# A change to a kernel

A Trainium2 kernel in raw Bass. Each change is traced through the code before it is run; then its result is given, and at the end why.

## The inputs

The reference program's inputs, by name, type and shape:

~~~text
x: float32 [2, 1024, 256]
ctx_768: float32 [2, 154, 192]
mask_BxS2_bf1: bool [2, 154]
g_xattn: float32 [4]
g_ffn: float32 [4]
L0_xattn_Wq: float32 [256, 256]
L0_xattn_Wk: float32 [192, 256]
L0_xattn_Wv: float32 [192, 256]
L0_xattn_Wo: float32 [256, 256]
L0_ffn_cn_w1: float32 [256, 256]
L0_ffn_cn_b1: float32 [256]
L0_ffn_cn_w2: float32 [256, 128]
L0_ffn_cn_b2: float32 [128]
L0_ffn_cn_w3: float32 [128, 64]
L0_ffn_cn_b3: float32 [64]
L0_ffn_cn_w4: float32 [64, 1]
L0_ffn_cn_b4: float32 [1]
L0_ffn_gc_w1: float32 [256, 128]
L0_ffn_gc_b1: float32 [128]
L0_ffn_gc_w2: float32 [128, 64]
L0_ffn_gc_b2: float32 [64]
L0_ffn_gc_w3: float32 [64, 1]
L0_ffn_gc_b3: float32 [1]
L0_ffn_adaptive_range: float32 [1]
L1_xattn_Wq: float32 [256, 512]
L1_xattn_Wk: float32 [192, 512]
L1_xattn_Wv: float32 [192, 512]
L1_xattn_Wout: float32 [512, 256]
L1_xattn_bout: float32 [256]
L1_ffn_w1: float32 [1024, 256]
L1_ffn_b1: float32 [1024]
L1_ffn_w2: float32 [256, 1024]
L1_ffn_b2: float32 [256]
L2_xattn_wq: float32 [256, 256]
L2_xattn_bq: float32 [256]
L2_xattn_wk: float32 [192, 256]
L2_xattn_bk: float32 [256]
L2_xattn_wv: float32 [192, 256]
L2_xattn_bv: float32 [256]
L2_xattn_wo: float32 [256, 256]
L2_xattn_bo: float32 [256]
L2_ffn_Wr: float32 [256, 8]
L2_ffn_br: float32 [8]
L2_ffn_W1: float32 [8, 256, 512]
L2_ffn_b1: float32 [8, 512]
L2_ffn_W2: float32 [8, 512, 256]
L2_ffn_b2: float32 [8, 256]
L3_xattn_Wq: float32 [256, 256]
L3_xattn_bq: float32 [256]
L3_xattn_Wk: float32 [192, 256]
L3_xattn_bk: float32 [256]
L3_xattn_Wv: float32 [192, 256]
L3_xattn_bv: float32 [256]
L3_xattn_Wo: float32 [256, 256]
L3_xattn_bo: float32 [256]
L3_xattn_ln_gamma: float32 [256]
L3_xattn_ln_beta: float32 [256]
L3_ffn_router_w: float32 [256, 16]
L3_ffn_router_b: float32 [16]
L3_ffn_w_gate: float32 [16, 256, 352]
L3_ffn_w_up: float32 [16, 256, 352]
L3_ffn_w_down: float32 [16, 352, 256]
L3_ffn_sw_gate: float32 [256, 352]
L3_ffn_sw_up: float32 [256, 352]
L3_ffn_sw_down: float32 [352, 256]
~~~

## The kernel

This version passes the check below. Parts that the changes do not touch are left out, as marked.

~~~python
import concourse.bass as bass
from concourse import mybir
from contextlib import ExitStack
F32 = mybir.dt.float32
BF16 = mybir.dt.bfloat16
U32 = mybir.dt.uint32
U8 = mybir.dt.uint8
ALU = mybir.AluOpType
ACT = mybir.ActivationFunctionType
AX = mybir.AxisListType
RMAX = bass.bass_isa.ReduceOp.max
P = 128
B, S, D = 2, 1024, 256
T = B * S
NT = T // P
CH = 512
NC = T // CH
TPC = CH // P
CPB = NC // B
DK = D // P
M, CD = 154, 192
MR = M - P
ROUND = 12582912.0
PHASES = 8
HEADS = {0: (16, 16), 1: (8, 64), 2: (16, 16), 3: (16, 16)}
E2, H2 = 8, 512
NTL = (2 * T + E2 * (P - 1)) // P
E3, F3 = 16, 352
CAP = 320
# ... lines 30 to 33 left out
    def __init__(self, banks, filled, read):
        self.banks, self.filled, self.read, self.order, self.emptied = banks, filled, read, {}, 0
    def take(self, pe, *key):
        i = len(self.order)
        assert key not in self.order, key
        self.order[key] = i
        if i >= len(self.banks):
            pe.wait_ge(self.read, i - len(self.banks) + 1)
        return self.banks[i % len(self.banks)]
    def n(self, *key):
        return self.order[key] + 1
    def get(self, eng, *key):
        assert self.order[key] == self.emptied, (key, self.order[key], self.emptied)
        self.emptied += 1
        eng.wait_ge(self.filled, self.order[key] + 1)
        return self.banks[self.order[key] % len(self.banks)]
class Steps:
    def __init__(self, eng, sem):
        self.eng, self.sem, self.count = eng, sem, 0
    def did(self, ins):
        self.count += 1
        ins.then_inc(self.sem, 1)
        return self.count
    def wait(self, count=None):
        self.eng.wait_ge(self.sem, self.count if count is None else count)
class Arena:
    def __init__(self, tensor, words):
        self.t, self.words, self.at = tensor, words, 0
    def reset(self):
        self.at = 0
# ... lines 64 to 78 left out
def bc(ap, shape):
    return ap.broadcast_to(shape)
def build(nc, A, out):
    ctx = ExitStack()
    with ctx:
        def sb(name, shape, dt=F32):
            return ctx.enter_context(nc.sbuf_tensor(name, shape, dt))
        def sem(name):
            return ctx.enter_context(nc.semaphore(name))
        banks = [ctx.enter_context(nc.psum_tensor(f"bank{i}", [P, 512], F32)) for i in range(8)]
        RA = Ring(banks[0:2], sem("a_bank_filled"), sem("a_bank_read"))
        RB = Ring(banks[2:5], sem("b_bank_filled"), sem("b_bank_read"))
        RC = Ring(banks[5:8], sem("c_bank_filled"), sem("c_bank_read"))
        RP = Ring(banks[0:4], sem("p_bank_filled"), sem("p_bank_read"))
        RQ = Ring(banks[4:8], sem("q_bank_filled"), sem("q_bank_read"))
        X = sb("X", [P, NT, D])
# ... lines 95 to 98 left out
        before = sb("before", [P, P], BF16)
# ... lines 100 to 119 left out
        WA = 4864
        warena = [Arena(sb(f"weights{i}", [P, WA]), WA) for i in range(2)]
        SA = 35500
        scratch = Arena(sb("scratch", [P, SA]), SA)
# ... lines 124 to 147 left out
        dve_st = sem("dve_steps")
# ... lines 149 to 173 left out
        XB = {2: 1, 3: 2, 4: 3, 6: 4}
# ... lines 175 to 183 left out
        EWN = 4
# ... lines 185 to 187 left out
        NXT = 6
# ... lines 189 to 191 left out
        NIN = 2 * B + 2
        ph = []
        loads = []
        def col(ap, n):
            return ap.rearrange("(m p) -> p m", p=P)
        def row(ap, n):
            return bc(ap.rearrange("(o n) -> o n", o=1), (P, n))
        def kin(ap):
            return ap.rearrange("(k p) n -> p k n", p=P)
        def ctxw(w, dst):
            return [(dst[:, 0, :], w[0:P, :]), (dst[0:CD - P, 1, :], w[P:CD, :])]
        for L in range(4):
            H, hd = HEADS[L]
            HD = H * hd
# ... lines 206 to 219 left out
            v["Wo"] = w.take((MT, D))
            ld += ctxw(A[pre + nm["Wk"]], v["Wk"])
            ld += ctxw(A[pre + nm["Wv"]], v["Wv"])
            ld.append((v["Wq"], kin(A[pre + nm["Wq"]])))
            if L == 2:
                v["bq"], v["bk"], v["bv"], v["bo"] = w.take((DK,)), w.take((DK,)), w.take((HD,)), w.take((D,))
                ld += [(v["bq"], col(A[pre + "bq"], DK)), (v["bk"], col(A[pre + "bk"], DK)),
                       (v["bv"], row(A[pre + "bv"], HD)), (v["bo"], row(A[pre + "bo"], D))]
            if L == 1:
                v["bo"] = w.take((D,))
                ld.append((v["bo"], row(A[pre + "bout"], D)))
            if L == 3:
                for k, s in (("bq", "bq"), ("bk", "bk"), ("bv", "bv"), ("bo", "bo"), ("lg", "ln_gamma"), ("lb", "ln_beta")):
                    v[k] = w.take((D,))
                    ld.append((v[k], row(A[pre + s], D)))
            if L == 0:
                v["m8"] = w.take((B * M,), U8)
                ld.append((v["m8"], bc(A["mask_BxS2_bf1"].rearrange("(o b) k -> o (b k)", o=1), (P, B * M))))
                v["m01"] = w.take((B * M,))
            ld.append((v["Wo"], A[pre + nm["Wo"]].rearrange("(k p) n -> p k n", p=P)))
            v["Y"] = scratch.take((NT, D))
            v["yT"] = scratch.take((DK, CH))
            v["V"] = scratch.take((B, H, v["vw"]))
            v["Vr"] = scratch.take((B, G, 4, v["vw"]))
            v["PT"] = scratch.take((2, 5, CH))
            if hd == 64:
                v["mx"] = scratch.take((NT, H))
                v["negm"] = scratch.take((NC, CH), BF16)
            if hd == 16:
                v["mx"] = scratch.take((NT, 4, 4))
                v["mxd"] = scratch.take((CH,))
                v["negm"] = scratch.take((NC, CH), BF16)
                v["negh"] = scratch.take((CH,), BF16)
                v["QT"] = scratch.take((NC, MT, CH))
                v["Kz"] = scratch.take((MT, B, 2, M))
                v["Kr"] = scratch.take((MT, B, 2, 4, 32))
                v["av"] = scratch.take((2, CH))
                v["O"] = scratch.take((TPC, HD))
                v["oT"] = scratch.take((MT, CH))
                v["rden"] = scratch.take((2, 4 * TPC))
            else:
                v["QT"] = scratch.take((MT, T))
                v["Kz"] = scratch.take((MT * B, hpm, M))
                v["Kr"] = scratch.take((MT * B, hpm, 32))
                v["KTs"] = scratch.take((MT, B * M))
                v["O"] = scratch.take((2, TPC, HD))
                v["rden"] = scratch.take((2, 16))
            if L == 0:
                ctxN = scratch.take((2 * B, CD))
                for k in ("val", "oh", "inv", "mp"):
                    v[k] = scratch.take((B * M,))
                v["any"] = scratch.take((2 * B,))
                v["cf"] = scratch.take((2 * B,))
                v["ctmp"] = scratch.take((2, B * M))
                v["ctxK"] = scratch.take((2, B * M))
                v["ctxV"] = scratch.take((2, B * M))
            v["gbo"] = scratch.take((D,))
            if L == 3:
                v["ss"] = scratch.take((NT + 4,))
                v["rs"] = scratch.take((NT + 4,))
                v["Kp"] = scratch.take((4, D))
                v["Qn"] = [v["Kp"], scratch.take((TPC, D))]
                v["gb"] = v["lb"]
                v["junk"] = scratch.take((D,))
            ph.append(v)
            loads.append(ld)
            w = warena[1]
            w.reset()
            scratch.reset()
            pre = f"L{L}_ffn_"
            v = dict()
            ld = []
            v["Y"] = scratch.take((NT, D))
            if L != 1:
                v["yT"] = scratch.take((DK, T))
            if L == 0:
                v["w1"], v["w2"], v["w3"], v["w4"] = w.take((DK, 256)), w.take((DK, 128)), w.take((64,)), w.take((1,))
                v["b1"], v["b2"], v["b3"], v["b4"] = w.take((DK,)), w.take((1,)), w.take((1,)), w.take((1,))
                v["g1"], v["g2"], v["g3"] = w.take((DK, 128)), w.take((64,)), w.take((1,))
                v["gb1"], v["gb2"], v["gb3"], v["ar"] = w.take((1,)), w.take((1,)), w.take((1,)), w.take((1,))
                o1 = lambda a: a.rearrange("(p o) -> p o", o=1)
                ld += [(v["g1"], kin(A[pre + "gc_w1"])), (v["g2"], A[pre + "gc_w2"]), (v["g3"][0:64], A[pre + "gc_w3"]),
                       (v["gb1"], o1(A[pre + "gc_b1"])), (v["gb2"][0:64], o1(A[pre + "gc_b2"])),
                       (v["gb3"], bc(o1(A[pre + "gc_b3"]), (P, 1))),
                       (v["w1"], kin(A[pre + "cn_w1"])), (v["w2"], kin(A[pre + "cn_w2"])),
                       (v["w3"], A[pre + "cn_w3"]), (v["w4"][0:64], A[pre + "cn_w4"]),
                       (v["b1"], col(A[pre + "cn_b1"], DK)), (v["b2"], o1(A[pre + "cn_b2"])),
                       (v["b3"][0:64], o1(A[pre + "cn_b3"])), (v["b4"], bc(o1(A[pre + "cn_b4"]), (P, 1))),
                       (v["ar"], bc(o1(A[pre + "adaptive_range"]), (P, 1)))]
                v["w4r"], v["g3r"] = scratch.take((P,)), scratch.take((P,))
                v["yS"] = scratch.take((DK, T))
                v["h1"] = scratch.take((DK, T))
                v["h2"] = scratch.take((T,))
                v["h3"] = scratch.take((T,))
                v["th"] = scratch.take((NC, CH))
                v["tmp"] = scratch.take((2, CH))
                v["msum"] = scratch.take((DK, NC))
                v["mean"] = scratch.take((DK, B))
                v["gh1"], v["gh2"], v["gt"] = scratch.take((B,)), scratch.take((B,)), scratch.take((B,))
                v["al"], v["be"] = scratch.take((1,)), scratch.take((B,))
                v["hb"] = scratch.take((2,))
            if L == 1:
                v["w1"], v["w2"] = w.take((FT1, D)), w.take((DK, F1))
                v["b1"] = w.take((FT1,))
                v["b2"] = w.take((D,))
                v["sw1"], v["iw1"] = w.take((FT1,)), w.take((FT1,))
                v["sw2"], v["iw2"] = w.take((DK,)), w.take((DK,))
                ld += [(v["w1"], A[pre + "w1"].rearrange("(f p) d -> p f d", p=P)),
                       (v["w2"], A[pre + "w2"].rearrange("(k p) f -> p k f", p=P)),
                       (v["b1"], col(A[pre + "b1"], FT1)), (v["b2"], row(A[pre + "b2"], D))]
                v["xi"] = scratch.take((NT, D), BF16)
                v["xT"] = scratch.take((DK, T), BF16)
                v["hi"] = scratch.t[:, 0:FT1 * T // 2].bitcast(BF16).rearrange("p (f t) -> p f t", f=FT1)
                assert scratch.at == FT1 * T // 2
                v["wi1"] = scratch.take((FT1, D), BF16)
                v["wi2"] = scratch.take((DK, F1), BF16)
                v["w1T"] = scratch.take((DK, F1), BF16)
                v["w2T"] = scratch.take((FT1, D), BF16)
                v["h"] = scratch.take((FT1, T))
                v["diag"] = scratch.take((DK, P))
                v["sw2r"] = scratch.take((D,))
                v["rowS"], v["rowT"], v["rowB"], v["rowI"] = (scratch.take((D,)) for _ in range(4))
                v["m"] = scratch.take((64,))
                v["sc"] = scratch.take((16,))
                v["sb1"], v["ib1"], v["bq1"] = scratch.take((FT1,)), scratch.take((FT1,)), scratch.take((FT1,))
                v["dn"] = scratch.take((2, 2, D))
                v["rnd"] = scratch.take((1,))
            if L >= 2:
                E = E2 if L == 2 else E3
                v["Wr"], v["br"] = w.take((DK, E)), w.take((E,))
                ld += [(v["Wr"], kin(A[pre + ("Wr" if L == 2 else "router_w")])),
                       (v["br"], row(A[pre + ("br" if L == 2 else "router_b")], E))]
                v["lg"], v["G"], v["oh"], v["pre"] = (scratch.take((NT, E)) for _ in range(4))
                v["oh2"] = scratch.take((NT, E))
                v["top"] = scratch.take((NT, 8))
                v["idx"] = scratch.take((NT, 8), U32)
                v["idf"] = scratch.take((NT, 8))
                v["r"] = scratch.take((12, NT))
                v["GT"] = scratch.take((T,))
            if L == 2:
                v["b1"], v["b2"] = w.take((E2 * H2,)), w.take((D,))
                ld += [(v["b1"], row(A[pre + "b1"].rearrange("e h -> (e h)"), E2 * H2)), (v["b2"][0:E2], A[pre + "b2"])]
                v["ohb"] = scratch.take((NT, E), BF16)
                v["ohs"] = scratch.take((NT + 1, E), BF16)
                v["W1"] = scratch.take((DK, E2 * H2))
                v["W2"] = scratch.take((H2 // P, E2 * D))
                v["xe"] = scratch.take((NXT, D))
                v["xeT"] = scratch.take((2, DK * P))
                v["h"] = scratch.take((2, H2))
                v["hT"] = scratch.take((2, H2 // P, P))
                v["ye"] = scratch.take((3, D))
                v["cnt"], v["til"], v["base"] = scratch.take((E,)), scratch.take((E,)), scratch.take((E,))
                v["cmp"] = scratch.take((NTL, E - 1))
                v["etf"], v["et"] = scratch.take((NTL,)), scratch.take((NTL,), U32)
                v["pk"], v["wk"] = scratch.take((NT, 2)), scratch.take((NT, 2))
                v["sidx"] = scratch.take((2 * NT,), U32)
                v["gidx"] = v["sidx"]
                v["yk"] = v["yT"].rearrange("p k (t d) -> p (k t) d", d=D)
            if L == 3:
                v["ohb"] = scratch.take((NT, E), BF16)
                v["ohs"] = scratch.take((NT + 1, E), BF16)
                v["Wg"] = scratch.take((3, DK, F3))
                v["Wu"] = scratch.take((3, DK, F3))
                v["Wd"] = scratch.take((3, 3, D))
                v["sg"] = scratch.take((4, CH))
                v["hT"] = scratch.take((2 * 3, CH))
                v["xe"] = scratch.take((3, 3, D))
                v["xeT"] = scratch.take((2 * DK, CAP))
                v["ye"] = scratch.take((3, 3, D))
                v["dump"], v["slot"], v["row"] = scratch.take((NT, 2)), scratch.take((NT, 2)), scratch.take((NT, 2))
                v["pk"], v["wk"] = scratch.take((NT, 2)), scratch.take((NT, 2))
                v["sidx"], v["gidx"] = scratch.take((2 * NT,), U32), scratch.take((2 * NT,), U32)
                v["yk"] = scratch.take((NT, D))
            ph.append(v)
            loads.append(ld)
        NPH = PHASES
        x_slots = nc.dram_tensor("x_slots", (E3 * CAP + 2 * T, D), F32, kind="Internal").ap()
        y_slots = nc.dram_tensor("y_slots", (E3 * CAP, D), F32, kind="Internal").ap()
        SHARED = ((0, 1), (2, 3))
        LA = {0: 0, 2: 1, 3: 2}
        def lnorm(p, c):
            return NC * p + c + 1
        ATT = [("front", 0), ("front", 1), ("back", 0), ("front", 2), ("tail", 0), ("back", 1),
               ("front", 3), ("tail", 1), ("back", 2), ("tail", 2), ("back", 3), ("tail", 3)]
        def steps16(L):
            has_max = L < 3
            if has_max:
                o = [("keys", 0), ("values", 0, 0), ("yT", 0), ("proj", 0), ("values", 0, 1)]
                o += [("max", 0, i, m) for m in range(2) for i in range(TPC)]
                o += [("negm", 0), ("rest", 0), ("yT", 1), ("proj", 1)]
            else:
                o = [("keys", 0), ("yT", 0), ("proj", 0), ("unit keys", 0), ("keys turned", 0), ("yT", 1), ("proj", 1),
                     ("unit", 0), ("turn", 0), ("unit", 1), ("turn", 1), ("values", 0, 0), ("values", 0, 1), ("rest", 0)]
            halves = [(i, m) for i in range(TPC) for m in range(2)]
            share = [halves[0:2], halves[2:5], halves[5:8], []]
            for c in range(NC):
                ahead = c + 2 < NC
                for g in range(4):
                    n = 4 * c + g
                    top = [("max", c + 1, *h) for h in share[g]] if has_max and c + 1 < NC else []
                    o += [("scores", c, g)] + top[0:1] + [("rem", c, g)]
                    if g == 2 and c:
                        o.append(("turn back", c - 1))
                    if g == 3 and has_max and c + 1 < NC:
                        o.append(("negm", c + 1))
                    if n:
                        o.append(("av", *divmod(n - 1, 4)))
                    o += top[1:2]
                    if g == 0 and ahead:
                        o.append(("yT", c + 2))
                    if n > 1:
                        o.append(("norm", *divmod(n - 2, 4)))
                    if g == 1 and ahead:
                        o.append(("proj", c + 2))
                    if g == 2 and ahead:
                        o.append(("unit", c + 2))
                    if g == 3 and ahead:
                        o.append(("turn", c + 2))
                    if g == 3 and c:
                        o.append(("tail", c - 1))
                    o += top[2:3]
            o += [("av", NC - 1, 3), ("norm", NC - 1, 2), ("norm", NC - 1, 3), ("turn back", NC - 1)]
            return o + [("tail", NC - 1)]
        def head(g, r):
            return 8 * (g // 2) + 2 * r + g % 2
        def shared_order(half):
            a, b = SHARED[half]
            return [("up", a), ("up", b), ("down", a), ("down", b)]
        def tile_steps():
            o = [("in", 0), ("in", 1)]
            for i in range(NTL + 2):
                o += [("up", i), ("in", i + 2), ("turn", i - 1), ("down", i - 2)]
            return [x for n, x in enumerate(o) if 0 <= x[1] < NTL and x not in o[:n]]
        block = ctx.enter_context(nc.Block())
        @block.tensor
        def _(pe):
            def transpose_y(p, v, c, ring=RA):
                pe.wait_ge(ln_y, lnorm(p, c))
                for d in range(DK):
                    bk = ring.take(pe, p, "yT", c, d)
                    for i in range(TPC):
                        last = pe.transpose(bk[:, i * P:(i + 1) * P], v["Y"][:, TPC * c + i, d * P:(d + 1) * P], ident[:])
                    last.then_inc(ring.filled, 1)
            def context_transposed(p):
                pe.wait_ge(consts, 1)
                pe.wait_ge(in_loaded, 16 * NIN)
                for b in range(B):
                    bk = RP.take(pe, p, "ctx", b)
                    pe.transpose(bk[:, 0:P], ctxN[:, b, 0:P], ident[:])
                    pe.transpose(bk[:, P:M], ctxN[0:MR, B + b, 0:P], ident[0:MR, 0:MR])
                    pe.transpose(bk[0:CD - P, 160:160 + P], ctxN[:, b, P:CD], ident[:])
                    pe.transpose(bk[0:CD - P, 160 + P:160 + M], ctxN[0:MR, B + b, P:CD],
                                 ident[0:MR, 0:MR]).then_inc(RP.filled, 1)
            def keys(p, v, ring=RB, cx=ctxT):
                for m in range(v["MT"]):
                    bk = ring.take(pe, p, "k", m)
                    pe.matmul(bk[:, 0:B * M], v["Wk"][:, 0, m * P:(m + 1) * P], cx[:, 0, :], start=True, stop=False)
                    pe.matmul(bk[:, 0:B * M], v["Wk"][0:CD - P, 1, m * P:(m + 1) * P], cx[0:CD - P, 1, :],
                              start=False, stop=True).then_inc(ring.filled, 1)
            def ctx_rows(p, v, kind, w, ring=RB, cx=ctxT, of=range(B), kept=None):
                HD = v["HD"]
                for b in of:
                    for s, (k0, kn) in enumerate(((0, P), (P, MR))):
                        bk = ring.take(pe, p, kind, b, s)
                        o = b * M + k0
                        pe.matmul(bk[0:kn, 0:HD], cx[:, 0, o:o + kn], w[:, 0, :], start=True, stop=False)
                        last = pe.matmul(bk[0:kn, 0:HD], cx[0:CD - P, 1, o:o + kn], w[0:CD - P, 1, :],
                                         start=False, stop=True)
                        if kept is not None:
                            last = pe.matmul(bk[0:kn, HD:HD + 1], kept[0:1, o:o + kn], ones[0:1, 0:1], start=True, stop=True)
                        last.then_inc(ring.filled, 1)
            def project(p, v, c, ring=RA, yT=None):
                for m in range(v["MT"]):
                    bk = ring.take(pe, p, "q", c, m)
                    for k in range(DK):
                        last = pe.matmul(bk[:], v["Wq"][:, k, m * P:(m + 1) * P], v["yT"][:, k, :],
                                         start=k == 0, stop=k == DK - 1)
                    last.then_inc(ring.filled, 1)
            def maxima_transposed(p, v, c, key):
                H = v["H"]
                pe.wait_ge(RB.read, RB.n(p, "mxs", c, *key))
                bk = RB.take(pe, p, "mx", c)
                for i in range(TPC):
                    last = pe.transpose(bk[0:H, i * P:(i + 1) * P], v["mx"][:, TPC * c + i, :], ident[:])
                last.then_inc(RB.filled, 1)
            def output(p, v, c, rows, ring=RB):
                for q in range(2):
                    bk = ring.take(pe, p, "out", c, q)
                    for i in range(2):
                        tt = 2 * q + i
                        for m, o in enumerate(rows):
                            last = pe.matmul(bk[:, i * D:(i + 1) * D], o[:, tt * P:(tt + 1) * P],
                                             v["Wo"][:, m, :], start=m == 0, stop=m == len(rows) - 1)
                    last.then_inc(ring.filled, 1)
            def attention16(p, L):
                v = ph[p]
                MT, G, has_max = v["MT"], v["G"], L < 3
                pe.wait_ge(w_loaded[p], 16 * len(loads[p]))
                kx, vx, kept = ctxT, ctxT, None
                if L == 0:
                    context_transposed(p)
                    kx, vx, kept = v["ctxK"], v["ctxV"], v["mp"]
                    pe.wait_ge(ck_made, 1)
                for what, c, *i in steps16(L):
                    b, s = c // CPB, c % 2
                    if what == "keys":
                        if has_max:
                            keys(p, v, RQ, kx)
                        else:
                            ctx_rows(p, v, "kp", v["Wk"], RQ)
                    elif what == "values":
                        ctx_rows(p, v, "v", v["Wv"], RQ, vx, i, kept)
                    elif what == "keys turned":
                        pe.wait_ge(kn_made, 1)
                        for m in range(MT):
                            bk = RQ.take(pe, p, "k", m)
                            for n in range(B):
                                pe.transpose(bk[:, n * M:n * M + P], v["Kp"][:, 2 * n, m * P:(m + 1) * P], ident[:])
                                last = pe.transpose(bk[:, n * M + P:(n + 1) * M], v["Kp"][0:MR, 2 * n + 1, m * P:(m + 1) * P],
                                                    ident[0:MR, 0:MR])
                            last.then_inc(RQ.filled, 1)
                    elif what == "yT":
                        transpose_y(p, v, c, RP)
                    elif what == "proj":
                        pe.wait_ge(RP.read, RP.n(p, "yT", c, DK - 1))
                        if has_max:
                            project(p, v, c, RP)
                            continue
                        for q in range(2):
                            bk = RQ.take(pe, p, "qp", c, q)
                            for j in range(2):
                                tt = 2 * q + j
                                for k in range(DK):
                                    last = pe.matmul(bk[:, j * D:(j + 1) * D], v["yT"][:, k, tt * P:(tt + 1) * P],
                                                     v["Wq"][:, k, :], start=k == 0, stop=k == DK - 1)
                            last.then_inc(RQ.filled, 1)
                    elif what == "turn" and not has_max:
                        pe.wait_ge(qn_made, c + 1)
                        for m in range(MT):
                            bk = RP.take(pe, p, "q", c, m)
                            for j in range(TPC):
                                last = pe.transpose(bk[:, j * P:(j + 1) * P], v["Qn"][s][:, j, m * P:(m + 1) * P], ident[:])
                            last.then_inc(RP.filled, 1)
                    elif what == "max":
                        t, m = i
                        if t == 0 and m == 0:
                            pe.wait_ge(RP.read, RP.n(p, "q", c, MT - 1))
                            if c == 0:
                                pe.wait_ge(kz16_made, MT * (LA[L] + 1))
                        for r in range(4):
                            rows = slice(32 * r, 32 * (r + 1))
                            bk = RQ.take(pe, p, "mxs", c, t, m, r)
                            pe.matmul(bk[:, 0:2 * M], v["QT"][rows, c, m, t * P:(t + 1) * P],
                                      v["Kz"][rows, m, b, :, :].rearrange("p e k -> p (e k)"), start=True, stop=True)\
                              .then_inc(RQ.filled, 1)
                    elif what == "negm":
                        pe.wait_ge(mxd_made, NC * LA[L] + c + 1)
                        bk = RQ.take(pe, p, "mx", c)
                        for t in range(TPC):
                            last = pe.transpose(bk[:, t * P:(t + 1) * P], v["mxd"][:, t * P:(t + 1) * P], ident[:])
                        last.then_inc(RQ.filled, 1)
                    elif what == "scores":
                        g = i[0]
                        m, e = divmod(g, 2)
                        if g == 0 and c == 0:
                            pe.wait_ge(kz16_made, MT * (LA[L] + 1))
                            pe.wait_ge(sel_made, 1)
                        if g == 0:
                            pe.wait_ge(RP.read, RP.n(p, "q", c, MT - 1))
                            if has_max:
                                pe.wait_ge(neg_made, NC * LA[L] + c + 1)
                        bks = []
                        for r in range(4):
                            rows = slice(32 * r, 32 * (r + 1))
                            bks.append(RP.take(pe, p, "s", c, g, r))
                            last = pe.matmul(bks[r][:], v["Kz"][rows, m, b, e, 0:P], v["QT"][rows, c, m, :],
                                             start=True, stop=not has_max)
                            if not has_max:
                                last.then_inc(RP.filled, 1)
                        if has_max:
                            for r in range(4):
                                rows = slice(32 * r, 32 * (r + 1))
                                pe.matmul(bks[r][:], selx[rows, g, :], v["negm"][rows, c, :], start=False, stop=True)\
                                  .then_inc(RP.filled, 1)
                    elif what == "rem":
                        g = i[0]
                        m, e = divmod(g, 2)
                        if g == 0 and c == 0:
                            pe.wait_ge(kr16_made, LA[L] + 1)
                        bk = RP.take(pe, p, "s", c, g, 4)
                        if has_max:
                            pe.matmul(bk[:], selxr[:, g, :, :].rearrange("p j k -> p (j k)"), v["negm"][:, c, :],
                                      start=True, stop=False)
                        pe.matmul(bk[:], v["Kr"][:, m, b, e, :, :].rearrange("p j k -> p (j k)"), v["QT"][:, c, m, :],
                                  start=not has_max, stop=True).then_inc(RP.filled, 1)
                    elif what == "av":
                        g = i[0]
                        if c == 0 and g == 0:
                            pe.wait_ge(v_made, 4 * (L + 1))
                        slot = (c * G + g) % 2
                        pe.wait_ge(RP.read, RP.n(p, "s", c, g, 4))
                        bk = RP.take(pe, p, "av", c, g)
                        for r in range(4):
                            pe.matmul(bk[32 * r:32 * (r + 1), :], v["V"][:, b, head(g, r), :],
                                      v["PT"][:, slot, r, :], start=True, stop=False)
                        pe.matmul(bk[:], v["Vr"][:, b, g, :, :].rearrange("p j d -> p (j d)"), v["PT"][:, slot, 4, :],
                                  start=False, stop=True).then_inc(RP.filled, 1)
                    elif what == "norm":
                        g = i[0]
                        pe.wait_ge(RP.read, RP.n(p, "av", c, g))
                        bk = RQ.take(pe, p, "norm", c, g)
                        for j in range(TPC):
                            last = pe.transpose(bk[:, j * P:(j + 1) * P], v["av"][:, g % 2, j * P:(j + 1) * P], ident[:])
                        last.then_inc(RQ.filled, 1)
                    elif what == "turn back":
                        pe.wait_ge(RQ.read, RQ.n(p, "norm", c, G - 1))
                        for m in range(MT):
                            bk = RP.take(pe, p, "oT", c, m)
                            for j in range(TPC):
                                last = pe.transpose(bk[:, j * P:(j + 1) * P], v["O"][:, j, m * P:(m + 1) * P], ident[:])
                            last.then_inc(RP.filled, 1)
                    elif what == "tail":
                        pe.wait_ge(RP.read, RP.n(p, "oT", c, MT - 1))
                        output(p, v, c, [v["oT"][:, m, :] for m in range(MT)], RQ)
            def attention(p, L):
# ... lines 645 to 647 left out
                def queries(c):
                    transpose_y(p, v, c)
                    pe.wait_ge(RA.read, RA.n(p, "yT", c, DK - 1))
                    project(p, v, c)
# ... lines 652 to 654 left out
                for what, c in ATT:
# ... lines 656 to 669 left out
                    elif what == "back":
# ... lines 671 to 674 left out
                        for g in range(G + 1):
                            if g < G:
                                for j in range(4):
                                    h = 4 * g + j
                                    bk = RC.take(pe, p, "s", c, g, j)
                                    pe.matmul(bk[:], v["Kz"][:, (h // hpm) * B + b, h % hpm, 0:P], v["QT"][:, h // hpm, cs],
                                              start=True, stop=False)
                                    if g == 0 and j == 0:
                                        pe.wait_ge(RB.read, RB.n(p, "mx", c))
                                    pe.matmul(bk[:], sel[:, h, :], v["negm"][:, c, :], start=False, stop=True)\
# ... lines 685 to 832 left out
            def route(p, L):
                v = ph[p]
                E = E2 if L == 2 else E3
# ... lines 836 to 852 left out
            def places(p, v, E, layer):
                pe.wait_ge(oh_made, layer - 1)
                bk = RB.take(pe, p, "pos")
                for t in range(NT):
                    last = pe.matmul(bk[:, t * E:(t + 1) * E], before[:], v["ohb"][:, t, :], start=True, stop=t == 0)
                    if t:
                        last = pe.matmul(bk[:, t * E:(t + 1) * E], onesb[:], v["ohs"][:, t, :], start=False, stop=True)
                if layer == 2:
                    last = pe.matmul(bk[:, NT * E:(NT + 1) * E], onesb[:], v["ohs"][:, NT, :], start=True, stop=True)
                last.then_inc(RB.filled, 1)
            def tiled_experts(p):
                v = ph[p]
                E = E2
# ... lines 866 to 917 left out
                def gate_up(s, key, moving, n):
                    for m in range(3):
                        fn = F3T[m]
                        for ring, w, name in ((RA, v["Wg"], "gate"), (RB, v["Wu"], "up")):
                            bk = ring.take(pe, p, name, *key, m)
                            for k in range(DK):
                                last = pe.matmul(bk[0:fn, 0:n], w[:, s, k, m * P:m * P + fn], moving(k),
                                                 start=k == 0, stop=k == DK - 1)
                            last.then_inc(ring.filled, 1)
# ... lines 927 to 943 left out
                def tokens_of(e):
                    pe.wait_ge(xe_loaded[e % 3], 16 * 2 * (e // 3 + 1))
                    for d in range(DK):
                        bk = RA.take(pe, p, "xeT", e, d)
                        for i, n in enumerate((P, P, CAP - 2 * P)):
                            last = pe.transpose(bk[:, i * P:i * P + n], v["xe"][0:n, e % 3, i, d * P:(d + 1) * P], ident[0:n, 0:n])
                        last.then_inc(RA.filled, 1)
# ... lines 951 to 970 left out
            for p in range(NPH):
                L = p // 2
# ... lines 973 to 985 left out
        def _(act):
# ... lines 987 to 989 left out
            def yT(p, v, c, ring=RA):
                for d in range(DK):
                    bk = ring.get(act, p, "yT", c, d)
                    o = v["yT"][:, d, :] if p % 2 == 0 else v["yT"][:, d, c * CH:(c + 1) * CH]
                    act.activation(o, bk[:], ACT.Copy).then_inc(ring.read, 1)
            def probabilities(p, v, c, g):
                n = c * v["G"] + g
                if n >= 2:
                    pc, pg = divmod(n - 2, v["G"])
                    act.wait_ge(RB.filled, RB.n(p, "av", pc, pg, TPC - 1))
                for j in range(5):
                    bk = RC.get(act, p, "s", c, g, j)
                    act.activation(v["PT"][:, n % 2, j, :], bk[:], ACT.Exp, scale=float(v["hd"]) ** -0.5).then_inc(RC.read, 1)
            def attention16(p, L):
                v = ph[p]
                MT, G = v["MT"], v["G"]
# ... lines 1006 to 1013 left out
                def exponentials(c, g, js):
                    n = c * G + g
                    if n >= 2 and js[0] == 0:
                        act.wait_ge(RP.filled, RP.n(p, "av", *divmod(n - 2, G)))
                    for j in js:
                        bk = RP.get(act, p, "s", c, g, j)
                        act.activation(v["PT"][:, n % 2, j, :], bk[:], ACT.Exp, scale=float(v["hd"]) ** -0.5).then_inc(RP.read, 1)
                for what, c, *i in steps16(L):
                    if what == "keys" and L == 3:
                        act.wait_ge(kn_clear, 1)
                        for n in range(4):
# ... lines 1025 to 1032 left out
                    if what == "yT":
                        yT(p, v, c, RP)
                    if what == "proj" and L == 3:
                        act.wait_ge(RQ.read, RQ.n(p, "qp", c, 1))
                        for t in range(TPC * c, TPC * (c + 1)):
# ... lines 1038 to 1041 left out
                    if what == ("turn" if L == 3 else "proj"):
                        for m in range(MT):
# ... lines 1044 to 1049 left out
                            ins.then_inc(RP.read, 1)
                    if what == "scores":
                        exponentials(c, i[0], range(4))
                    if what == "rem":
                        exponentials(c, i[0], [4])
                    if what == "av":
                        n = c * G + i[0]
                        if n >= 2:
                            act.wait_ge(RQ.filled, RQ.n(p, "norm", *divmod(n - 2, G)))
                        bk = RP.get(act, p, "av", c, i[0])
                        act.activation(v["av"][:, i[0] % 2, :], bk[:], ACT.Copy).then_inc(RP.read, 1)
# ... lines 1061 to 1064 left out
            def attention(p, L):
                v = ph[p]
                MT = v["MT"]
# ... lines 1068 to 1133 left out
            def logits(p, v, c, E):
                bk = RA.get(act, p, "lgT", c)
                act.activation(v["GT"][0:E, c * CH:(c + 1) * CH], bk[0:E, :], ACT.Copy).then_inc(RA.read, 1)
# ... lines 1137 to 1171 left out
                def silu(n, width):
                    e, c, m = items[n]
                    fn = F3T[m]
                    if n >= 4:
                        act.wait_ge(RB.read, RB.n(p, "up", *items[n - 4]))
                    bk = RA.get(act, p, "gate", e, c, m)
                    act.activation(v["sg"][0:fn, n % 4, 0:width], bk[0:fn, 0:width], ACT.Silu).then_inc(RA.read, 1)
                for n in range(3 * 2):
                    silu(n, CH)
                def tokens_of(e):
                    for d in range(DK):
                        bk = RA.get(act, p, "xeT", e, d)
                        act.activation(v["xeT"][:, e % 2 * DK + d, :], bk[:, 0:CAP], ACT.Copy).then_inc(RA.read, 1)
# ... lines 1185 to 1200 left out
            for p in range(NPH):
                L = p // 2
# ... lines 1203 to 1215 left out
        def _(pool):
# ... lines 1217 to 1258 left out
            def selections():
# ... lines 1260 to 1276 left out
                pool.sem_inc(sel_made, 1)
            def norm(p, chunks=range(NC)):
                for c in chunks:
                    ts = slice(TPC * c, TPC * (c + 1))
                    pool.wait_ge(ln_stats, lnorm(p, c))
                    rsqrt(rstd[:, ts], mv[:, ts, 1], True)
                    pool.sem_inc(ln_rstd, 1)
            def add_row(row, made, n, p):
                pool.wait_ge(ln_y, lnorm(p, NC - 1))
                pool.wait_ge(made, n)
                for c in range(NC):
                    a = X[:, TPC * c:TPC * (c + 1), :]
                    last = pool.tensor_tensor(a, a, bc(row.unsqueeze(1), (P, TPC, D)), ALU.add)
                last.then_inc(xbias, 1)
# ... lines 1291 to 1306 left out
            def rsqrt(o, a, add):
                n = o.shape[-1]
                st.did(pool.tensor_scalar(o, a, 1e-5, None, ALU.add) if add else pool.tensor_scalar(o, a, 1e-24, None, ALU.max))
                st.wait()
                st.did(pool.tensor_tensor(o, o, nhalf[:, 0:n], ALU.pow))
                st.wait()
            def attention16(p, L):
                v = ph[p]
                MT = v["MT"]
                if L == 3:
                    pool.memset(v["ss"][:], 1.0).then_inc(kn_clear, 1)
                norm(p, range(0, 2))
                if L < 3:
                    clear(p, L)
                if L == 0:
                    selections()
                for what, c, *i in steps16(L):
                    ts = slice(TPC * c, TPC * (c + 1))
                    if what == "keys" and L == 3:
                        pool.wait_ge(kss_made, 1)
                        rsqrt(v["rs"][:, NT:NT + 4], v["ss"][:, NT:NT + 4], False)
                        pool.sem_inc(krs_made, 1)
                        clear(p, L)
                    elif what == ("keys turned" if L == 3 else "keys"):
# ... lines 1331 to 1336 left out
                        last.then_inc(kr16_made, 1)
                    elif what == "proj" and L == 3:
                        pool.wait_ge(qss_made, c + 1)
                        rsqrt(v["rs"][:, ts], v["ss"][:, ts], False)
                        pool.sem_inc(qrs_made, 1)
                    elif what == "unit" and L == 3:
                        pool.wait_ge(qn_made, c + 1)
                        a = v["Y"][:, ts, :]
                        pool.tensor_tensor(a, a, bc(v["bo"][:].unsqueeze(1), (P, TPC, D)), ALU.add).then_inc(qbo_made, 1)
                    elif what == "rest":
                        norm(p, range(2, NC))
                    elif what == "scores" and L and (c, i[0]) == (0, 0):
                        add_row((v["gb"] if L == 3 else v["gbo"])[:], gbo_made, L, p)
                    elif what == "tail" and L == 3:
                        pool.wait_ge(post_stats, c + 1)
                        rsqrt(rstd[:, ts], mv[:, ts, 1], True)
                        pool.sem_inc(post_z, 1)
            def attention(p, L):
                v = ph[p]
                norm(p)
                clear(p, L)
                for n in range(v["MT"] * B):
                    pool.wait_ge(kz_made, n + 1)
                    pool.tensor_copy(v["Kr"][:, n, :, 0:MR], v["Kz"][:, n, :, P:M]).then_inc(kr_made, 1)
                add_row(v["gbo"][:], gbo_made, L, p)
            for p in range(NPH):
                L = p // 2
# ... lines 1364 to 1366 left out
                if p % 2 == 0:
                    (attention if L == 1 else attention16)(p, L)
                    continue
                norm(p)
                if L == 1:
                    for n in range(2):
# ... lines 1373 to 1402 left out
        def _(dve):
# ... lines 1404 to 1422 left out
            def add_out(bk, q, scalar):
                a = X[:, 2 * q:2 * q + 2, :]
                return dve.scalar_tensor_tensor(a, bk[:].rearrange("p (t d) -> p t d", t=2), scalar, a, ALU.mult, ALU.add)
            def over(p, ring=RB):
                dve.wait_ge(ring.read, ring.emptied)
                dve.sem_inc(phase_over, 1)
            def prepare(p, L, v):
                dve.wait_ge(w_loaded[p], 16 * len(loads[p]))
                if p == 0:
                    dve.wait_ge(tg_made, 1)
                if L in (1, 2):
                    dve.tensor_scalar(v["gbo"][:], v["bo"][:], tg[:, L:L + 1], None, ALU.mult).then_inc(gbo_made, 1)
                if L == 3:
                    st.did(dve.tensor_scalar(v["lg"][:], v["lg"][:], tg[:, L:L + 1], None, ALU.mult))
                    dve.tensor_scalar(v["gb"][:], v["lb"][:], tg[:, L:L + 1], None, ALU.mult).then_inc(gbo_made, 1)
                x_norm(p, range(0, 2) if L != 1 else range(NC))
# ... lines 1439 to 1479 left out
            def negated_maxima(p, v, c):
                H = v["H"]
                bk = RB.get(dve, p, "mx", c)
                st.did(dve.tensor_scalar(v["negm"][0:H, c, :], bk[0:H, :], -1.0, None, ALU.mult))
                st.wait()
                dve.scalar_tensor_tensor(v["negm"][32:32 + H, c, :], bk[0:H, :], -1.0, v["negm"][0:H, c, :],
                                         ALU.mult, ALU.subtract).then_inc(RB.read, 1)
# ... lines 1487 to 1517 left out
            def attention16(p, L):
                v = ph[p]
                H, MT, G, HD = (v[k] for k in ("H", "MT", "G", "HD"))
# ... lines 1521 to 1536 left out
                for what, c, *i in steps16(L):
# ... lines 1538 to 1551 left out
                    elif what == "values":
                        values(p, L, v, RQ, i)
                    elif what == "proj" and L == 3:
                        for q in range(2):
                            bk = RQ.get(dve, p, "qp", c, q)
# ... lines 1557 to 1559 left out
                    elif what == "unit keys":
# ... lines 1561 to 1566 left out
                        dve.sem_inc(kn_made, 1)
                    elif what == "unit" and L == 3:
                        dve.wait_ge(qrs_made, c + 1)
                        if c == 0:
# ... lines 1571 to 1589 left out
                    elif what == "negm":
# ... lines 1591 to 1596 left out
                        dve.sem_inc(neg_made, 1)
                    elif what == "norm":
                        g = i[0]
                        m, e = divmod(g, 2)
                        bk = RQ.get(dve, p, "norm", c, g)
                        a = bk[:].rearrange("p (q j d) -> p q j d", j=4, d=32)
                        w = v["rden"][:, g % 2, :].rearrange("p (q j) -> p q j", j=4)
# ... lines 1604 to 1606 left out
                        dve.tensor_tensor(o, a[:, :, :, 0:16], bc(w.unsqueeze(3), (P, TPC, 4, 16)), ALU.mult)\
                           .then_inc(RQ.read, 1)
                    elif what == "tail":
                        if L and c == 0:
                            dve.wait_ge(xbias, XB[p])
                        if L < 3:
# ... lines 1613 to 1641 left out
            def attention(p, L):
# ... lines 1643 to 1654 left out
                for what, c in ATT:
# ... lines 1656 to 1674 left out
                    else:
                        if c == 0:
                            dve.wait_ge(xbias, XB[p])
                        for q in range(2):
                            bk = RB.get(dve, p, "out", c, q)
                            add_out(bk, 2 * c + q, tg[:, L:L + 1]).then_inc(RB.read, 1)
                        if c == 1 and p + 1 < NPH:
                            round_weights(p + 1)
                over(p)
# ... lines 1684 to 1760 left out
                def scale(n):
                    st.wait()
                    dve.sem_inc(xmax_made, 1)
                    dve.wait_ge(xall_made, n + 1)
                    st.did(dve.tensor_scalar(v["sc"][:, 4 + n:5 + n], v["sc"][:, n:n + 1], 1e-8, 1.0 / 255.0, ALU.max, ALU.mult))
                    st.wait()
                    st.did(dve.reciprocal(v["sc"][:, 6 + n:7 + n], v["sc"][:, 4 + n:5 + n]))
                    st.wait()
# ... lines 1769 to 1836 left out
            def experts(p, L):
                v = ph[p]
                E = E2 if L == 2 else E3
# ... lines 1840 to 1844 left out
                for c in range(NC):
# ... lines 1846 to 1865 left out
                    for t in range(TPC * c, TPC * (c + 1)):
                        st.did(dve.max(v["top"][:, t, :], v["lg"][:, t, :]))
                    st.wait()
                    for t in range(TPC * c, TPC * (c + 1)):
                        st.did(dve.max_index(v["idx"][:, t, :], v["top"][:, t, :], v["lg"][:, t, :]))
                    st.wait()
                    st.did(dve.tensor_copy(v["idf"][:, ts, 0:2], v["idx"][:, ts, 0:2]))
# ... lines 1873 to 1885 left out
                if L == 2:
                    st.did(dve.tensor_tensor(r[:, 0, :], v["top"][:, :, 1], v["top"][:, :, 0], ALU.subtract))
                    st.wait()
                    dve.sem_inc(ex_ready, 1)
# ... lines 1890 to 1896 left out
                else:
                    st.did(dve.tensor_tensor(r[:, 2, :], v["top"][:, :, 0], v["top"][:, :, 1], ALU.add))
                    st.wait()
                    st.did(dve.tensor_scalar(r[:, 3, :], r[:, 2, :], 1e-9, None, ALU.add))
                    st.wait()
                    st.did(dve.reciprocal(r[:, 4, :], r[:, 3, :]))
                    st.wait()
                    st.did(dve.tensor_tensor(r[:, 5, :], v["top"][:, :, 0], r[:, 4, :], ALU.mult))
                    st.did(dve.tensor_tensor(r[:, 6, :], v["top"][:, :, 1], r[:, 4, :], ALU.mult))
                    g0, g1 = r[:, 5, :], r[:, 6, :]
                st.wait()
# ... lines 1908 to 1935 left out
            def tile_slots(p, v):
                E = E2
# ... lines 1938 to 1968 left out
            def combine(v, n, c):
                for t in range(TPC * c, TPC * (c + 1)):
                    if t % 2 == 0:
                        dve.wait_ge(gathered[t // 2], 16 * 4 * n)
                    for k in range(2):
                        src = (v["Y"] if k == 0 else v["yk"])[:, t, :]
                        st.did(dve.scalar_tensor_tensor(X[:, t, :], src, v["wk"][:, t, k:k + 1], X[:, t, :], ALU.mult, ALU.add))
                        st.wait()
                if n == 2:
                    dve.sem_inc(x_out, 1)
            def expert_out(p, e, c, gate_of):
                for q in range(2):
                    bk = RB.get(dve, p, "dn", e, c, q)
                    for i in range(2):
                        t = (2 * c + q) * 2 + i
                        ins = dve.scalar_tensor_tensor(X[:, t, :], bk[:, i * D:(i + 1) * D], gate_of(t), X[:, t, :],
                                                       ALU.mult, ALU.add)
                    ins.then_inc(RB.read, 1)
# ... lines 1987 to 2019 left out
                def product(e, c, slot, width):
                    nonlocal n
                    for m in range(3):
                        fn = F3T[m]
                        dve.wait_ge(RA.read, RA.n(p, "gate", e, c, m))
                        bk = RB.get(dve, p, "up", e, c, m)
                        dve.tensor_tensor(v["hT"][0:fn, slot * 3 + m, 0:width], v["sg"][0:fn, n % 4, 0:width],
                                          bk[0:fn, 0:width], ALU.mult).then_inc(RB.read, 1)
                        n += 1
                def shared(half):
                    for what, c in shared_order(half):
                        if what == "down":
                            if half:
                                combine(v, 2, SHARED[0][c % 2])
                            expert_out(p, E3, c, lambda t: gate)
                            continue
                        if half:
                            dve.wait_ge(RC.filled, RC.n(p, "dn", E3 - 2 + c % 2, 1))
                        product(E3, c, c % 2, CH)
# ... lines 2039 to 2047 left out
            for p in range(NPH):
                L = p // 2
# ... lines 2050 to 2060 left out
        def _(sp):
            def load(p):
                if p >= 2:
                    sp.wait_ge(phase_over, p - 1)
                for dst, src in loads[p]:
                    sp.dma_start(dst, src, allow_slow_non_contiguous=True).then_inc(w_loaded[p], 16)
# ... lines 2067 to 2081 left out
            for p in range(NPH):
                L = p // 2
# ... lines 2084 to 2095 left out
                    def tile_tokens(i):
                        if i >= NXT:
                            sp.wait_ge(RA.filled, RA.n(p, "in", i - NXT))
                        sp.dma_start(v["xe"][:, i % NXT, :], x_slots[i * P:(i + 1) * P, :]).then_inc(xt_loaded[i % NXT], 16)
# ... lines 2100 to 2108 left out
                def expert_weights(i):
                    s, e = i % 3, i - 1
                    if i == 3:
                        sp.wait_ge(RB.filled, RB.n(p, "dn", E3, SHARED[0][1], 1))
                    elif i > 3:
                        sp.wait_ge(RC.filled, RC.n(p, "dn", e - 3, 1))
                    g, u, d = (A[pre + n][e] if 0 <= e < E3 else A[pre + "s" + n] for n in ("w_gate", "w_up", "w_down"))
                    for dst, src in ((v["Wg"][:, s], kin(g)), (v["Wu"][:, s], kin(u)),
                                     (v["Wd"][:, s, 0:2], d[0:2 * P, :].rearrange("(m p) n -> p m n", p=P)),
                                     (v["Wd"][0:F3 - 2 * P, s, 2], d[2 * P:F3, :])):
                        sp.dma_start(dst, src).then_inc(ew_loaded[s], 16)
                def expert_tokens(e):
                    if e >= 3:
                        sp.wait_ge(RA.filled, RA.n(p, "xeT", e - 3, DK - 1))
                    x = x_slots[e * CAP:(e + 1) * CAP, :]
                    sp.dma_start(v["xe"][:, e % 3, 0:2, :], x[0:2 * P, :].rearrange("(t p) d -> p t d", p=P))\
                      .then_inc(xe_loaded[e % 3], 16)
                    sp.dma_start(v["xe"][0:CAP - 2 * P, e % 3, 2, :], x[2 * P:CAP, :]).then_inc(xe_loaded[e % 3], 16)
# ... lines 2127 to 2150 left out
def kernel(**inputs):
# ... lines 2152 to 2156 left out
    for name, value in inputs.items():
        a = np.ascontiguousarray(value)
        arrays[f"in_{name}"] = a
        aps[name] = nc.dram_tensor(f"in_{name}", a.shape, mybir.dt.from_np(a.dtype), kind="ExternalInput").ap()
    out = nc.dram_tensor("out_x", (B, S, D), F32, kind="ExternalOutput").ap()
# ... lines 2162 to 2165 left out
~~~

## The check

Each version is built for the chip and then run in the instruction-level simulator with its race detector on. The run must end, and the outputs must be finite and agree with the reference within bounds. A version can fail by a data race, a semaphore race, a deadlock, NaN or inf, wrong values, a read of memory that it has not written, or a refusal by the build. The simulator fills memory that was never written with NaN and refuses most reads of bytes that still belong to an earlier tile. The race detector takes semaphore waits and drains, with what follows from them, as order. Queue order serves between TensorE's matmuls and transposes, except in the row-tile case below; on another engine it does not order a compute instruction's write after an earlier compute instruction's read, whatever the distance. It also counts as data races, when nothing orders them, two engines on one PSUM bank and 32-partition quadrant, reads included; two matmuls from different row tiles of one tiling mode into one bank and quadrant; and two Pool instructions in which different Q7 cores both read or both write the same 16 partitions, the cores being counted from each operand's start partition. A wait on an engine's compute instruction covers its earlier compute instructions. Most reads of SBUF or PSUM bytes last written under another tensor's name are refused, padding included.

## Change 1, to the kernel above

~~~diff
--- before.py
+++ after.py
@@ -417,26 +417,27 @@
                 for g in range(4):
                     n = 4 * c + g
                     top = [("max", c + 1, *h) for h in share[g]] if has_max and c + 1 < NC else []
-                    o += [("scores", c, g)] + top[0:1] + [("rem", c, g)]
+                    o += [("scores", c, g)] + top[0:1]
+                    if n > 1:
+                        o.append(("norm", *divmod(n - 2, 4)))
+                    if g == 3 and c:
+                        o.append(("tail", c - 1))
+                    o.append(("rem", c, g))
+                    o += top[1:2]
                     if g == 2 and c:
                         o.append(("turn back", c - 1))
                     if g == 3 and has_max and c + 1 < NC:
                         o.append(("negm", c + 1))
                     if n:
                         o.append(("av", *divmod(n - 1, 4)))
-                    o += top[1:2]
                     if g == 0 and ahead:
                         o.append(("yT", c + 2))
-                    if n > 1:
-                        o.append(("norm", *divmod(n - 2, 4)))
                     if g == 1 and ahead:
                         o.append(("proj", c + 2))
                     if g == 2 and ahead:
                         o.append(("unit", c + 2))
                     if g == 3 and ahead:
                         o.append(("turn", c + 2))
-                    if g == 3 and c:
-                        o.append(("tail", c - 1))
                     o += top[2:3]
             o += [("av", NC - 1, 3), ("norm", NC - 1, 2), ("norm", NC - 1, 3), ("turn back", NC - 1)]
             return o + [("tail", NC - 1)]
~~~

### Trace

1. The diff, in order. All of it is in `steps16`, which the printed PE, ACT, Pool and DVE parts of `attention16` walk.
   - `top[1:2]` moves from after `av` to after `rem` (RQ banks, the maxima).
   - `norm(n-2)` moves from after `av` to before `rem` (RQ banks, `v["av"]`, `v["O"]`, `v["rden"]`).
   - `tail(c-1)` moves from the end of g=3 to before `rem` (RQ banks, `v["oT"]`, X).
   - `turn back(c-1)`, `negm` and `av` keep their relative order, but now follow `norm` and `top[1:2]`.
   - No shape, size or semaphore changes.

2. Does `norm(n-2)` still have its source? PE issues `pe.wait_ge(RP.read, RP.n(p, "av", c, g))`. At n=2, av(0,0) was issued in the n=1 trip. At n=6, av(1,0) was issued at n=5. At n=15, av(3,1) was issued at n=14. ACT reaches that copy before the scores of trip n, so the wait is satisfiable. ACT's reuse of `v["av"][:, g % 2]` waits on `RQ.filled` of the norm two earlier, which now comes sooner. Nothing breaks here.

3. Does `tail(c-1)` at g=3 have its input? It waits `RP.read` for oT(c-1), and `turn back(c-1)` is at g=2 of the same chunk. `negm(c+1)` still follows every maximum, since `share[3]` is empty and the last halves are issued at g=2. Ring keys are assigned when PE walks the list, and the printed readers walk the same list, so the `get` order follows. The DVE part of `tail` is mostly left out. No fault is visible here.

4. Does `turn back(c-1)` still see chunk c-1 in O? For hd 16, `v["O"] = scratch.take((TPC, HD))` has one copy, reused by every chunk. PE reads it with `pe.transpose(bk[...], v["O"][:, j, m * P:(m + 1) * P], ident[:])`. DVE's norm writes it through `o`, with the multiply that does `.then_inc(RQ.read, 1)`. The definition of `o` is in left-out lines 1604 to 1606, but O is the only token-major buffer that `turn back` reads after waiting on `RQ.read` of norm.
   - Old order at g=2: turn back(c-1), av, norm(c,0). DVE's `RQ.get` on norm(c,0) waits for a PE transpose later than turn back, so its completion covers the reads of O.
   - New order at g=2: scores, top0, norm(c,0), rem, top1, turn back(c-1), av. The fill of norm(c,0) no longer covers turn back.

5. First trip, c=1, g=2, n=6, L=0. PE transposes av for norm(1,0) into RQ index i, and DVE may then overwrite the columns of heads 0, 2, 4, 6 in O. `top[1:2]` is one max step with four RQ takes, i+1 to i+4. Take i+4 waits `read >= i+1`, which is DVE's write for norm(1,0). That write is therefore ordered before turn back(0), which transposes chunk 1's group 0 as chunk 0's: wrong values, but no race in this trip. c=2 behaves alike.

6. Last trip, c=3, g=2, n=14: `c + 1 < NC` is false, so `top` is empty. PE issues scores(3,2), norm(3,0), rem(3,2), turn back(2). Between norm(3,0) and turn back(2), PE waits only on RP takes (ACT reads) and on `RQ.read >= RQ.n(p, "norm", 2, 3)`, the norm before this one. ACT's reads in this stretch depend on `RP.filled`, not on DVE's read of norm(3,0). On the other side, DVE's `RQ.get` waits only for the norm(3,0) transposes, which precede turn back. Neither side orders DVE's write of O against PE's reads of O: a data race.

7. Could a wait in lines 1604 to 1606 close it? Those lines must at least fill `w` and define `o`; whether they hold a wait on oT is unseen. If DVE waited there for `RP.filled` of oT(c-1), trip c=1 would stop: the take of step 5 needs norm(1,0) read, and turn back comes after that take. Such a wait gives a deadlock instead of a pass. The old order did not need one, by step 4.

8. Remaining place: `top[1:2]` at g=1 precedes av(n-1). It takes RQ only while av takes RP, and its QT wait concerns a projection from an earlier chunk, so nothing is held up.

9. Ranking: the stale-O overwrite is certain at c=1 but shows only in the output comparison. The unordered O accesses at c=3 of the first 16-wide attention are what the race detector should report first. A hidden wait would turn this into a hang. The forecast is a data race on `v["O"]` between DVE's norm(3,0) and PE's turn back(2).

Verdict before the run: it fails with a data race (chance of passing: 4 in 100).

### Result

The version failed with a data race.

~~~text
RaceCondition: Single-core race (core 0)
READ(scratch) without proper synchronization with prior op WRITE(scratch) which is DVE instruction #262, but this READ is only synchronized with DVE instructions through #260.
Prior Instruction I-10997 : DVE TensorTensor wait:S[dve_steps]>=81 out=[dt.float32@scratch_set+21712:[[35500, 128], [256, 4], [32, 4], [1, 16]]] in=[dt.float32@bank6_set:[[512, 128], [32, 16], [1, 16]], dt.float32@scratch_set+23760:[[35500, 128], [1, 16], [0, 16]]] op=AluOpType.mult  update:S[q_bank_read]++1
Current Instruction I-889 :  PE Matmult wait:S[p_bank_read]>=107 out=[dt.float32@bank2_set:[[512, 128], [1, 128]]] in=[dt.float32@ident_set:[[128, 128], [1, 128]], dt.float32@scratch_set+21712:[[35500, 128], [1, 128]]] start_tensor_calc=True stop_tensor_calc=True is_transpose=True tile_size=(128, 128) tile_position=(0, 0) 
~~~

## Trying a fix

Step 6 found it. DVE #262 writes `v["O"]` at scratch+21712 from bank6 as `norm(3,0)`. The PE transpose into bank2, waiting `p_bank_read` >= 107, is RP index 110: `turn back(2)`. A repair must place turn back(c-1) before norm(c,0), which also cures step 5's stale values.

~~~diff
--- before.py
+++ after.py
@@ -419,4 +419,6 @@
                     top = [("max", c + 1, *h) for h in share[g]] if has_max and c + 1 < NC else []
                     o += [("scores", c, g)] + top[0:1]
+                    if g == 2 and c:
+                        o.append(("turn back", c - 1))
                     if n > 1:
                         o.append(("norm", *divmod(n - 2, 4)))
@@ -425,6 +427,4 @@
                     o.append(("rem", c, g))
                     o += top[1:2]
-                    if g == 2 and c:
-                        o.append(("turn back", c - 1))
                     if g == 3 and has_max and c + 1 < NC:
                         o.append(("negm", c + 1))
~~~

At g=2 `turn back(c-1)` now precedes `norm(c,0)`, so DVE's fill wait for that norm covers PE's reads of O. Its input, norm(c-1,3), is issued at g=1, and tail(c-1) still follows at g=3. Both rings shift banks, but takes and reads walk one list. The left-out ACT and DVE branches, above all the layer 3 tail, could still hold a wait or buffer use that the earlier tail upsets; that risk looks small. Chance of passing: 88 in 100.

The patched version passed the check.

The pass confirms the order and the moved `norm` and `tail` under the check; the patched version was not run on a chip. The patch cures the fault. It gives up the norm, `rem` and maxima issued ahead of `turn back` at g=2. "Both rings shift banks" holds for the patched version against the kernel; the patch itself moves only RP takes. "A repair must place" is too strong: a second copy of O, chosen by chunk parity, would also keep the old chunk's values, if scratch has room for it. The remark on left-out ACT and DVE branches was a guess.

## Why change 1 failed

The deciding rule is in the check: a wait on an engine's compute instruction covers its earlier compute instructions. Before the change, `turn back` stood ahead of norm(c,0), so DVE's `RQ.get` waited for a later PE fill that covered the reads of O. A chip would be harmed: the Trainium skill's architecture page says engines run in parallel and meet only through semaphores, so PE can transpose the next chunk's values.

The trace in hindsight. The forecast was right, and steps 4 and 6 decided it; both hold.

One side remark is false. Step 8 says "its QT wait concerns a projection from an earlier chunk". The moved `top[1:2]` steps are (0,1), (1,1) and (3,0), while the wait needs `t == 0 and m == 0`, so they carry no such wait.

Step 5's arithmetic recounts: take i+4 waits for read i+1. Its wrong values at c=1 were not run to a comparison.

Step 7 rested on left-out lines. The first result settles that doubt: no hidden wait ordered the pair or hung the run. Step 3's left-out `tail` lines stay unseen; the patched version keeps that move and passed.

To carry over. When steps of a software pipeline are reordered, list the buffers that are reused and check that each new write is still ordered after the last read of the old values, by that read's own completion or by something that covers it, and that each read still comes before the write that replaces its values. Check the last trip too, where optional steps that supplied ring waits drop out.
